# A change to a kernel

A Trainium2 kernel in raw Bass for eight cores. Each change is traced through the code before it is run; then its result is given, and at the end why.

## The kernel

This version passes the check below.

~~~python
import numpy as np
import ml_dtypes
from contextlib import ExitStack
import concourse.bass as bass
import concourse.mybir as mybir
from concourse.bass_utils import run_bass_kernel_spmd
F32 = mybir.dt.float32
BF16 = mybir.dt.bfloat16
FP8 = mybir.dt.float8e4
I32 = mybir.dt.int32
Alu = mybir.AluOpType
Act = mybir.ActivationFunctionType
AX = mybir.AxisListType
D = 1024
E2 = 2048
HID = 4096
KC = 8
NH = 16
NK = 15
CORE_T = 4096
PADL = 128
HALO = 128
IN_T = PADL + CORE_T + HALO
NT = 33
NO = 32
NX = 4
TW = 142
MAGIC = 12582912.0
RSQ = 1597463007.0
WIN = 256
NW = 16
HC = 32
STEPS = NW * HC
FW = 8 + WIN + 8
LAG = 14
C_MX, C_S2 = 6, 8
RND0 = 12
NU = 64
SLOTS = 4
MU_STEP = 5
QU_STEP = 4
QU_FROM = 15
def bg_units(p):
    if 0 <= p and p * MU_STEP < NU:
        return [("mu", u) for u in range(p * MU_STEP, min(NU, (p + 1) * MU_STEP))]
    if p >= QU_FROM and (p - QU_FROM) * QU_STEP < NU:
        i = (p - QU_FROM) * QU_STEP
        return [("qu", u) for u in range(i, min(NU, i + QU_STEP))]
    return []
def build_nc():
    nc = bass.Bass("TRN2", target_bir_lowering=False)
    ap = lambda name, shape, dt, kind: nc.dram_tensor(name, shape, dt, kind=kind).ap()
    x_h = ap("xin", [IN_T, D], F32, "ExternalInput")
    W1_h = ap("W1", [D, E2], F32, "ExternalInput")
    b1_h = ap("b1r", [128, 512], F32, "ExternalInput")
    W2_h = ap("W2", [D, D], F32, "ExternalInput")
    b2b_h = ap("b2b", [128, D], F32, "ExternalInput")
    csw_h = ap("cswr", [128, NH * NK], F32, "ExternalInput")
    w1T_h = ap("fw1t", [D, HID], F32, "ExternalInput")
    cw_h = ap("fcw", [128, HC * 3], F32, "ExternalInput")
    cb_h = ap("fcb", [128, HC], F32, "ExternalInput")
    w2T_h = ap("fw2t", [HID, D], F32, "ExternalInput")
    idb_h = ap("identb", [128, 128], BF16, "ExternalInput")
    out_h = ap("out", [CORE_T, D], F32, "ExternalOutput")
    scr_n = ap("scr_n", [NT + 1, 128, D], BF16, "Internal")
    scr_r = ap("scr_r", [CORE_T, D], F32, "Internal")
    scr_T = ap("scr_T", [NH, 143 * 128], BF16, "Internal")
    ctx = ExitStack()
    ps = lambda name, shape, dt: ctx.enter_context(nc.psum_tensor(name, shape, dt))
    sem = lambda name: ctx.enter_context(nc.semaphore(name))
    sbk = lambda c, name, shape, dt=F32: c.enter_context(nc.sbuf_tensor(name, shape, dt))
    sb = lambda name, shape, dt=F32: sbk(ctx, name, shape, dt)
    q1 = sb("q1", [128, KC * HID], FP8)
    q2 = sb("q2", [128, HC * D], FP8)
    idb = sb("idb", [128, 128], BF16)
    idf = sb("idf", [128, 128])
    cwc = sb("cw_c", [128, HC * 3])
    cbc = sb("cb_c", [128, HC])
    qsum = sb("qsum", [128, 2 * 64])
    qsc = sb("qsc", [128, 8])
    rsp = sb("rsp", [128, 6], BF16)
    rspt = sb("rspt", [128, 4])
    onesb = sb("onesb", [128, 128], BF16)
    nTw = sb("nTw", [128, 2 * KC * FW], BF16)
    ca = ExitStack()
    sa = lambda name, shape, dt=F32: sbk(ca, name, shape, dt)
    W1s = sa("W1s", [128, KC * E2], BF16)
    xn = sa("xn", [128, D])
    xnT = sa("xnT", [128, 2 * D], BF16)
    xnb = sa("xnb", [128, D], BF16)
    nbf = sa("nbf", [128, D], BF16)
    nT = sa("nT", [128, 2 * D], BF16)
    sg = sa("sg", [128, 2 * 512])
    stg = sa("stg", [128, SLOTS * D])
    W2s = sa("W2s", [128, KC * D], BF16)
    convT = sa("convT", [128, KC * WIN], BF16)
    xglu = sa("xglu", [128, 5 * D], BF16)
    Tz = sa("Tz", [128, NH * TW], BF16)
    b2b = sa("b2b_c", [128, D])
    xr = sa("xr", [128, NX * D])
    rt = sa("rt", [128, 2 * D])
    brow = sa("brow", [128, 512], BF16)
    bsel = sa("bsel", [128, 4 * 128], BF16)
    lnc = sa("lnc", [128, 2 * 24])
    ca.close()
    cf = ExitStack()
    sf = lambda name, shape, dt=F32: sbk(cf, name, shape, dt)
    tapA = sf("tapA", [128, 3 * WIN])
    y4 = sf("y4", [128, 2 * 4 * WIN])
    ab4 = sf("ab4", [128, 2 * 4 * WIN])
    mx = sf("mx", [128, 4 * WIN])
    mf = sf("mf", [128, WIN])
    srow = sf("srow", [128, WIN])
    s2b = sf("s2b", [128, 2 * WIN])
    fcol = sf("fcol", [128, 16])
    h2a = sf("h2a", [128, HC * WIN])
    h2b = sf("h2b", [128, HC * WIN])
    n2T = sf("n2T", [128, 2 * HC * 128], BF16)
    qt = sf("qt", [128, 2 * D])
    ro = sf("ro", [128, 2 * D])
    cf.close()
    h2 = [h2a, h2b]
    bk = [ps(f"bk{i}", [128, 512], F32) for i in range(6)]
    bT = ps("bT", [128, 1024], BF16)
    bC = ps("bC", [128, 512], F32)
    bTf = bT[:].bitcast(F32)
    q1f = q1[:].bitcast(F32)
    q2f = q2[:].bitcast(F32)
    land = [q1f[:, i * D:(i + 1) * D] for i in range(8)] + [q2f[:, i * D:(i + 1) * D] for i in range(8)]
    fex = rt[:, 0:240]
    fmx = rt[:, 240:256]
    bcol = rt[:, 256:260]
    b1f = rt[:, D:D + 512]
    b1m = rt[:, D + 512:2 * D]
    zero = convT[:, 0:1144]
    f15 = convT[:, 1144:1144 + NH * NK]
    f1bank = [bk[0], bk[1], bk[2]]
    f2bank = [(bk[3], bk[4]), (bk[5], bTf)]
    d_c = sem("d_const")
    d_cw = sem("d_cw_consts")
    d_z = sem("d_zeros")
    d_t1 = sem("d_filter_stored")
    d_t2 = sem("d_toeplitz")
    d_w1 = [[sem(f"d_W1_{s}_{i}") for i in range(KC)] for s in range(2)]
    d_w2 = [sem(f"d_W2_{i}") for i in range(KC)]
    d_x = [sem(f"d_x{i}") for i in range(NX)]
    d_r = [sem("d_r0"), sem("d_r1")]
    d_n = [sem("d_n0"), sem("d_n1")]
    d_bg = [sem(f"d_stage{i}") for i in range(SLOTS)]
    d_nw = [sem("d_win0"), sem("d_win1")]
    d_rl = [sem("d_resid0"), sem("d_resid1")]
    d_xa = [sem("d_x_added0"), sem("d_x_added1")]
    d_o = [sem("d_out0"), sem("d_out1")]
    p_set = sem("p_memsets")
    p_rs = sem("p_rstd")
    p_ch = sem("p_chain")
    p_q = sem("p_h_scaled")
    a_exp = sem("a_exp")
    a_w1 = sem("a_W1_cast")
    a_w2 = sem("a_W2_cast")
    a_xb = sem("a_xn_bf16")
    a_xT = sem("a_xnT")
    a_sg = [sem("a_gate0"), sem("a_gate1")]
    a_cT = sem("a_convT")
    a_abs = sem("a_abs_sum")
    a_t = sem("a_w_scaled")
    a_q = sem("a_w_ternary")
    a_A = sem("a_tap_mid")
    a_h = sem("a_silu")
    a_ab = sem("a_abs_h")
    a_s2 = sem("a_s2b")
    v_ch = sem("v_chain")
    v_fs = sem("v_filter_shifted")
    v_f = sem("v_filter")
    v_br = sem("v_bias_rows")
    v_w1 = sem("v_W1_cast")
    v_bn = sem("v_stats")
    v_xn = sem("v_xn")
    v_n = sem("v_n_bf16")
    v_nT = sem("v_nT")
    v_gl = [sem("v_glu0"), sem("v_glu1")]
    v_r = sem("v_attn")
    v_cl = sem("v_w_clipped")
    v_sp = sem("v_scale_split")
    v_qs = sem("v_scales")
    v_B = sem("v_tap_left")
    v_Y = sem("v_taps")
    v_m = sem("v_running_max")
    v_fo = sem("v_max_folded")
    v_sr = sem("v_scale_rows")
    v_q = sem("v_h_rounded")
    v_o = sem("v_out")
    t_x = sem("t_xnT")
    t_n = sem("t_nT")
    t_w = [sem("t_W1_set0"), sem("t_W1_set1")]
    t_cv = sem("t_conv")
    t_o = sem("t_W2")
    t_sc = sem("t_scale_sum")
    t_f1 = sem("t_ffn1")
    t_mx = sem("t_maxT")
    t_s2 = sem("t_scaleT")
    t_f2 = sem("t_ffn2")
    xs = lambda p: xr[:, (p % NX) * D:(p % NX + 1) * D]
    xv = lambda t: t.rearrange("p (k c) -> p k c", k=KC)
    def conv_use(p, u):
        return 4 * ((p - 3) // 2) + u + 1
    def is_conv(p):
        return p % 2 == 1 and 3 <= p <= 33
    def is_w2(p):
        return p % 2 == 0 and 4 <= p <= 34
    def sp_n(e, p):
        e.wait_ge(v_nT, p + 1)
        e.dma_start(out=scr_n[p + 1], in_=nT[:, (p % 2) * D:(p % 2 + 1) * D]).then_inc(d_n[p % 2], 16)
    def sp_r(e, t):
        e.wait_ge(v_r, 2 * t + 2)
        e.dma_start(out=scr_r[t * 128:(t + 1) * 128, :], in_=rt[:, (t % 2) * D:(t % 2 + 1) * D]).then_inc(d_r[t % 2], 16)
    def sp_x(e, p):
        if p >= NX:
            e.wait_ge(v_xn, p - NX + 1)
        e.dma_start(out=xs(p), in_=x_h[PADL + 128 * p:PADL + 128 * (p + 1), :]).then_inc(d_x[p % NX], 16)
    def w1_load(e, s, kc):
        e.dma_start(out=land[s * KC + kc].rearrange("p (h c) -> p h c", h=2),
                    in_=W1_h[kc * 128:(kc + 1) * 128, :].rearrange("p (h c) -> p h c", h=2)[:, :, s * 512:(s + 1) * 512]
                    ).then_inc(d_w1[s][kc], 16)
    def sp_win(e, w):
        if w >= 2:
            e.wait_ge(t_f1, HC * (w - 1))
        nw = nTw[:, (w % 2) * KC * FW:(w % 2 + 1) * KC * FW].rearrange("p (k c) -> p k c", k=KC)
        for i in range(2):
            e.dma_start(out=nw[:, :, 8 + 128 * i:136 + 128 * i], in_=xv(scr_n[2 * w + 1 + i])).then_inc(d_nw[w % 2], 16)
        e.dma_start(out=nw[:, :, 0:8], in_=xv(scr_n[2 * w])[:, :, 120:128]).then_inc(d_nw[w % 2], 16)
        e.dma_start(out=nw[:, :, 264:272], in_=xv(scr_n[2 * w + 3])[:, :, 0:8]).then_inc(d_nw[w % 2], 16)
    def sp_resid(e, t):
        if t >= 2:
            e.wait_ge(d_o[t % 2], 16 * (t // 2))
        o = (t % 2) * D
        e.dma_start(out=ro[:, o:o + D], in_=scr_r[t * 128:(t + 1) * 128, :]).then_inc(d_rl[t % 2], 16)
    def sp_out(e, t):
        e.wait_ge(v_o, 2 * t + 2)
        e.dma_start(out=out_h[t * 128:(t + 1) * 128, :], in_=ro[:, (t % 2) * D:(t % 2 + 1) * D]).then_inc(d_o[t % 2], 16)
    def sp(e):
        sp_x(e, 0)
        for kc in range(0, KC, 2):
            w1_load(e, 0, kc)
        sp_x(e, 1)
        for kc in range(0, KC, 2):
            w1_load(e, 1, kc)
        sp_x(e, 2)
        e.wait_ge(p_set, 2)
        flat = scr_T.rearrange("h c -> (h c)").rearrange("(p c) -> p c", p=128)
        e.dma_start(out=flat[:, 0:1144], in_=zero).then_inc(d_z, 16)
        e.dma_start(out=flat[:, 1144:2288], in_=zero).then_inc(d_z, 16)
        e.dma_start(out=scr_n[0], in_=zero[:, 0:D]).then_inc(d_z, 16)
        sp_x(e, 3)
        for kc in range(KC):
            if kc % 2 == 0:
                e.wait_ge(v_w1, kc // 2 + 1)
            else:
                e.wait_ge(a_w1, kc // 2 + 1)
            e.dma_start(out=land[kc], in_=W2_h[kc * 128:(kc + 1) * 128, :]).then_inc(d_w2[kc], 16)
        e.wait_ge(d_z, 48)
        e.wait_ge(v_f, 1)
        e.dma_start(out=scr_T.rearrange("h (t c) -> t h c", c=143)[:, :, 0:NK],
                    in_=f15.rearrange("p (h c) -> p h c", h=NH)).then_inc(d_t1, 16)
        sp_n(e, 0)
        for p in range(0, 33):
            if p == 1:
                e.wait_ge(d_t1, 16)
                e.dma_start(out=Tz[:].rearrange("p (h c) -> p h c", h=NH),
                            in_=scr_T[:, 0:TW * 128].rearrange("h (t c) -> t h c", c=TW)).then_inc(d_t2, 16)
            if is_w2(p - 1):
                sp_r(e, p - 4)
            if p + 4 < NT:
                sp_x(e, p + 4)
            if p + 1 < NT:
                sp_n(e, p + 1)
            if is_w2(p):
                sp_r(e, p - 4)
        e.wait_ge(d_n[0], 16 * 17)
        e.wait_ge(d_n[1], 16 * 16)
        sp_win(e, 0)
        sp_win(e, 1)
        sp_r(e, 29)
        sp_r(e, 30)
        sp_r(e, 31)
        e.wait_ge(d_r[0], 16 * 16)
        e.wait_ge(d_r[1], 16 * 16)
        sp_resid(e, 0)
        sp_resid(e, 1)
        for t in range(NO):
            if t % 2 == 0 and t // 2 + 2 < NW:
                sp_win(e, t // 2 + 2)
            sp_out(e, t)
            if t + 2 < NO:
                sp_resid(e, t + 2)
        e.wait_ge(d_o[0], 16 * 16)
        e.wait_ge(d_o[1], 16 * 16)
    def pool_rstd(e, p):
        c = (p % 2) * 24
        v, y, t = lnc[:, c + 14:c + 15], lnc[:, c + 15:c + 16], lnc[:, c + 16:c + 17]
        yi = y.bitcast(I32)
        e.wait_ge(v_bn, p + 1)
        base = 10 * p
        e.tensor_scalar(yi, v.bitcast(I32), -0.5, RSQ, Alu.mult, Alu.add).then_inc(p_ch, 1)
        for it in range(3):
            e.wait_ge(p_ch, base + 3 * it + 1)
            e.tensor_scalar(t, y, y, v, Alu.mult, Alu.mult).then_inc(p_ch, 1)
            e.wait_ge(p_ch, base + 3 * it + 2)
            e.tensor_scalar(t, t, -0.5, 1.5, Alu.mult, Alu.add).then_inc(p_ch, 1)
            e.wait_ge(p_ch, base + 3 * it + 3)
            e.tensor_tensor(y, y, t, Alu.mult).then_inc(p_ch, 1)
        e.wait_ge(p_ch, base + 10)
        e.nop().then_inc(p_rs, 1)
    def pool_xr(e, t):
        e.wait_ge(d_rl[t % 2], 16 * (t // 2 + 1))
        o = (t % 2) * D
        e.dma_start(out=ro[:, o:o + D], in_=x_h[PADL + t * 128:PADL + (t + 1) * 128, :],
                    accum_op=Alu.add).then_inc(d_xa[t % 2], 16)
    def pool(e):
        e.dma_start(out=fex, in_=csw_h[:]).then_inc(d_c, 16)
        e.dma_start(out=idb[:], in_=idb_h[:]).then_inc(d_c, 16)
        e.dma_start(out=b1f, in_=b1_h[:]).then_inc(d_c, 16)
        e.memset(onesb[:], 1.0).then_inc(p_set, 1)
        e.memset(zero, 0.0).then_inc(p_set, 1)
        pool_rstd(e, 0)
        pool_rstd(e, 1)
        e.dma_start(out=b2b[:], in_=b2b_h[:]).then_inc(d_cw, 16)
        e.dma_start(out=cwc[:], in_=cw_h[:]).then_inc(d_cw, 16)
        e.dma_start(out=cbc[:], in_=cb_h[:]).then_inc(d_cw, 16)
        for p in range(2, NT):
            pool_rstd(e, p)
        e.wait_ge(v_r, 64)
        e.wait_ge(d_r[0], 16 * 16)
        e.wait_ge(d_r[1], 16 * 16)
        for w in range(NW):
            e.wait_ge(a_s2, w + 1)
            for c in range(8):
                ch8 = 8 * w + c
                t, hq = c // 4, c % 4
                if ch8 >= 2:
                    e.wait_ge(v_q, ch8 - 1)
                hin = h2[w % 2][:, hq * 8 * WIN:(hq + 1) * 8 * WIN].rearrange("p (h c) -> p h c", h=8)
                sv = s2b[:, (w % 2) * WIN + t * 128:(w % 2) * WIN + (t + 1) * 128]
                e.tensor_tensor(qt[:, (ch8 % 2) * D:(ch8 % 2 + 1) * D].rearrange("p (h c) -> p h c", h=8),
                                hin[:, :, t * 128:(t + 1) * 128], sv[:, None, :].to_broadcast([128, 8, 128]),
                                Alu.mult).then_inc(p_q, 1)
                if hq == 2:
                    pool_xr(e, 2 * w + t)
    def pe_tx(e, p):
        e.wait_ge(a_xb, p + 1)
        if p:
            e.wait_ge(v_nT, p)
        for kc in range(KC):
            i = e.transpose(bT[:, kc * 128:(kc + 1) * 128], xnb[:, kc * 128:(kc + 1) * 128], idb[:])
        i.then_inc(t_x, 1)
    def pe_tn(e, p):
        e.wait_ge(v_n, p + 1)
        e.wait_ge(a_xT, p + 1)
        for kc in range(KC):
            i = e.transpose(bT[:, kc * 128:(kc + 1) * 128], nbf[:, kc * 128:(kc + 1) * 128], idb[:])
        i.then_inc(t_n, 1)
    def w1_cast_wait(e, s, kc):
        if kc % 2 == 0:
            e.wait_ge(v_w1, 4 * s + kc // 2 + 1)
        else:
            e.wait_ge(a_w1, 4 * s + kc // 2 + 1)
    def pe_w1(e, p, s, ks):
        g, a = bk[2 * s], bk[2 * s + 1]
        xT = xnT[:, (p % 2) * D:(p % 2 + 1) * D]
        for kc in ks:
            if kc == 0:
                e.wait_ge(a_xT, p + 1)
                if p:
                    e.wait_ge(v_gl[s], p)
            if p == 0 and s == 0:
                w1_cast_wait(e, 0, kc)
            if p == 0 and s == 1:
                w1_cast_wait(e, 1, kc)
            lhs = xT[:, kc * 128:(kc + 1) * 128]
            w = W1s[:, kc * E2:(kc + 1) * E2]
            e.matmul(g[:, 0:512], lhs, w[:, D + 512 * s:D + 512 * s + 512], start=(kc == 0), stop=False)
            e.matmul(a[:, 0:512], lhs, w[:, 512 * s:512 * s + 512], start=(kc == 0), stop=False)
        if ks[-1] == KC - 1:
            if p == 0 and s == 0:
                e.wait_ge(v_br, 1)
            e.matmul(g[:, 0:512], bsel[:, (2 + s) * 128:(3 + s) * 128], brow[:], start=False, stop=True)
            e.matmul(a[:, 0:512], bsel[:, s * 128:(s + 1) * 128], brow[:], start=False, stop=True).then_inc(t_w[s], 1)
    def pe_conv(e, p, u):
        G = (p - 3) // 2
        n = conv_use(p, u)
        if n > 1:
            e.wait_ge(a_cT, n - 1)
        e.wait_ge(v_gl[u // 2], min(2 * G + 3, NT))
        if n == 1:
            e.wait_ge(d_t2, 16)
        for cc in range(2):
            for hp in range(2):
                h = 4 * u + 2 * cc + hp
                for j, (tau, lo, hi, o) in enumerate(((2 * G, 7, 142, 0), (2 * G + 1, 0, 135, 121),
                                                      (2 * G + 2, 0, 7, 249), (2 * G - 1, 135, 142, 0))):
                    if tau < 0:
                        continue
                    i = e.matmul(bC[hp * 64:(hp + 1) * 64, cc * 256 + o:cc * 256 + o + hi - lo],
                                 xglu[:, (tau % 5) * D + h * 64:(tau % 5) * D + (h + 1) * 64],
                                 Tz[:, h * TW + lo:h * TW + hi],
                                 start=(cc == 0 and j == 0), stop=True, skip_group_check=True)
        i.then_inc(t_cv, 1)
    def pe_w2(e, t):
        G = t // 2
        e.wait_ge(a_cT, 4 * G + 4)
        if t:
            e.wait_ge(v_r, 2 * t)
        for j in range(KC):
            if t == 0:
                e.wait_ge(a_w2, j + 1)
            lhs = convT[:, j * WIN + (t % 2) * 128:j * WIN + (t % 2 + 1) * 128]
            e.matmul(bk[4][:, 0:512], lhs, W2s[:, j * D:j * D + 512], start=(j == 0), stop=(j == KC - 1))
            i = e.matmul(bk[5][:, 0:512], lhs, W2s[:, j * D + 512:(j + 1) * D], start=(j == 0), stop=(j == KC - 1))
        i.then_inc(t_o, 1)
    def pe_f1(e, k):
        w, hc = k // HC, k % HC
        bank = f1bank[k % 3]
        if hc == 0:
            e.wait_ge(d_nw[w % 2], 64 * (w // 2 + 1))
        if k == 0:
            e.wait_ge(a_q, NU)
            e.wait_ge(v_gl[0], NT)
            e.wait_ge(a_sg[1], NT)
        if k >= 3:
            e.wait_ge(v_Y, k - 2)
        for kc in range(KC):
            o = ((w % 2) * KC + kc) * FW + 7
            i = e.matmul(bank[:, 0:258], q1[:, kc * HID + hc * 128:kc * HID + (hc + 1) * 128],
                         nTw[:, o:o + 258], start=(kc == 0), stop=(kc == KC - 1))
        i.then_inc(t_f1, 1)
    def pe_f2(e, v):
        t, u = v // 16, v % 16
        s = t % 2
        b0, b1 = f2bank[s]
        if u == 0 and t >= 2:
            e.wait_ge(v_o, 2 * (t - 1))
        if v == 0:
            e.wait_ge(v_gl[1], NT)
            e.wait_ge(v_r, 64)
        if u % 4 == 0:
            e.wait_ge(v_q, 4 * t + u // 4 + 1)
        for hc in (2 * u, 2 * u + 1):
            lhs = n2T[:, (s * HC + hc) * 128:(s * HC + hc + 1) * 128]
            e.matmul(b0[:, 0:512], lhs, q2[:, hc * D:hc * D + 512],
                     start=(hc == 0), stop=(hc == HC - 1))
            i = e.matmul(b1[:, 0:512], lhs, q2[:, hc * D + 512:(hc + 1) * D],
                         start=(hc == 0), stop=(hc == HC - 1))
        i.then_inc(t_f2, 1)
    def pe(e):
        e.wait_ge(d_c, 48)
        pe_tx(e, 0)
        pe_tn(e, 0)
        for p in range(0, NT):
            nx = p + 1 < NT
            if nx:
                pe_tx(e, p + 1)
            if is_conv(p):
                pe_conv(e, p, 0)
            if p == 14:
                e.wait_ge(v_sp, 1)
                e.wait_ge(a_cT, 24)
                for k3 in range(3):
                    i = e.matmul(bC[:, 0:2], onesb[:], rsp[:, 2 * k3:2 * k3 + 2], start=(k3 == 0), stop=(k3 == 2))
                i.then_inc(t_sc, 1)
            pe_w1(e, p, 0, range(0, KC))
            if nx:
                pe_tn(e, p + 1)
            if is_conv(p):
                pe_conv(e, p, 1)
            if is_w2(p):
                pe_w2(e, p - 4)
            pe_w1(e, p, 1, range(0, 4))
            if is_conv(p):
                pe_conv(e, p, 2)
            pe_w1(e, p, 1, range(4, KC))
            if is_conv(p):
                pe_conv(e, p, 3)
            if is_w2(p):
                pe_w2(e, p - 3)
        for u in range(4):
            pe_conv(e, 33, u)
            pe_f1(e, u)
        pe_w2(e, 30)
        pe_f1(e, 4)
        pe_f1(e, 5)
        pe_w2(e, 31)
        for k in range(STEPS + HC + LAG):
            w, j = k // HC - 1, k % HC
            if 0 <= w < NW and j == C_MX:
                e.wait_ge(v_fo, w + 1)
                if w:
                    e.wait_ge(a_s2, w)
                for t in range(2):
                    i = e.transpose(bC[:, t * 128:(t + 1) * 128], mf[:, t * 128:(t + 1) * 128], idf[:])
                i.then_inc(t_mx, 1)
            if 0 <= w < NW and j == C_S2:
                e.wait_ge(v_sr, w + 1)
                for t in range(2):
                    i = e.transpose(bC[:, 256 + t * 128:256 + (t + 1) * 128], srow[:, t * 128:(t + 1) * 128], idf[:])
                i.then_inc(t_s2, 1)
            if 6 <= k < STEPS:
                pe_f1(e, k)
            v = k - HC - LAG
            if v >= 0:
                pe_f2(e, v)
    def bg_load(e, n):
        u = n % NU
        dst = stg[:, (n % SLOTS) * D:(n % SLOTS + 1) * D]
        if u < 32:
            src = w1T_h[(u // 4) * 128:(u // 4 + 1) * 128, (u % 4) * D:(u % 4 + 1) * D]
        else:
            src = w2T_h[(u - 32) * 128:(u - 31) * 128, :]
        e.dma_start(out=dst, in_=src).then_inc(d_bg[n % SLOTS], 16)
    def act_bg(e, kind, u):
        n = u if kind == "mu" else NU + u
        buf = stg[:, (n % SLOTS) * D:(n % SLOTS + 1) * D]
        e.wait_ge(d_bg[n % SLOTS], 16 * (n // SLOTS + 1))
        if kind == "mu":
            e.activation(buf, buf, Act.Abs, accum_out=qsum[:, u:u + 1]).then_inc(a_abs, 1)
            if u >= 1 and n - 1 + SLOTS < 2 * NU:
                e.wait_ge(a_abs, u)
                bg_load(e, n - 1 + SLOTS)
        else:
            if u == 0:
                e.wait_ge(v_qs, 1)
                e.wait_ge(a_abs, NU)
                bg_load(e, n - 1 + SLOTS)
            e.activation(buf, buf, Act.Copy, bias=MAGIC, scale=qsc[:, 2 + u // 32:3 + u // 32]).then_inc(a_t, 1)
            if u:
                act_bg_fin(e, u - 1)
    def act_bg_fin(e, u):
        n = NU + u
        buf = stg[:, (n % SLOTS) * D:(n % SLOTS + 1) * D]
        e.wait_ge(v_cl, u + 1)
        if u < 32:
            dst = q1[:, (u // 4) * HID + (u % 4) * D:(u // 4) * HID + (u % 4 + 1) * D]
        else:
            dst = q2[:, (u - 32) * D:(u - 31) * D]
        e.activation(dst, buf, Act.Copy, bias=-MAGIC, saturate=False).then_inc(a_q, 1)
        if u >= 1 and n - 1 + SLOTS < 2 * NU:
            e.wait_ge(a_q, u)
            bg_load(e, n - 1 + SLOTS)
    def act_xb(e, p):
        e.wait_ge(v_xn, p + 1)
        if p:
            e.wait_ge(t_x, p)
        e.activation(xnb[:], xn[:], Act.Copy).then_inc(a_xb, 1)
    def act_xT(e, p):
        e.wait_ge(t_x, p + 1)
        if p >= 2:
            e.wait_ge(t_w[1], p - 1)
        e.activation(xnT[:, (p % 2) * D:(p % 2 + 1) * D], bT[:], Act.Copy).then_inc(a_xT, 1)
    def act_sig(e, p, s):
        e.wait_ge(t_w[s], p + 1)
        if p:
            e.wait_ge(v_gl[s], p)
        e.activation(sg[:, s * 512:(s + 1) * 512], bk[2 * s][:, 0:512], Act.Sigmoid).then_inc(a_sg[s], 1)
    def act_cv(e, p, u):
        n = conv_use(p, u)
        e.wait_ge(t_cv, n)
        if u == 0 and n > 1:
            e.wait_ge(t_o, 2 * ((p - 3) // 2))
        if n == 1:
            e.wait_ge(d_t1, 16)
        e.activation(convT[:, 2 * u * WIN:(2 * u + 2) * WIN], bC[:, 0:512], Act.Copy).then_inc(a_cT, 1)
    def act_A(e, k):
        hc = k % HC
        bank = f1bank[k % 3]
        e.wait_ge(t_f1, k + 1)
        if k >= 3:
            e.wait_ge(v_Y, k - 2)
        e.activation(tapA[:, (k % 3) * WIN:(k % 3 + 1) * WIN], bank[:, 1:1 + WIN], Act.Identity,
                     bias=cbc[:, hc:hc + 1], scale=cwc[:, hc * 3 + 1:hc * 3 + 2]).then_inc(a_A, 1)
    def act_silu(e, Q):
        w, q = Q // 8, Q % 8
        e.wait_ge(v_Y, 4 * Q + 4)
        if w >= 2 and q == 0:
            e.wait_ge(p_q, 8 * (w - 1))
        if Q == 8:
            e.wait_ge(d_r[0], 16 * 16)
            e.wait_ge(d_r[1], 16 * 16)
        e.activation(h2[w % 2][:, q * 1024:(q + 1) * 1024], y4[:, (Q % 2) * 1024:(Q % 2 + 1) * 1024],
                     Act.Silu).then_inc(a_h, 1)
    def act_abs(e, Q):
        w, q = Q // 8, Q % 8
        e.wait_ge(a_h, Q + 1)
        if Q >= 2:
            e.wait_ge(v_m, 7 * ((Q - 2) // 8) + max((Q - 2) % 8, 1))
        e.activation(ab4[:, (Q % 2) * 1024:(Q % 2 + 1) * 1024], h2[w % 2][:, q * 1024:(q + 1) * 1024],
                     Act.Abs).then_inc(a_ab, 1)
    def act_w1(e, s):
        for kc in range(1, KC, 2):
            e.wait_ge(d_w1[s][kc], 16)
            e.activation(W1s[:, kc * E2:(kc + 1) * E2].rearrange("p (h c) -> p h c", h=2)[:, :, s * 512:(s + 1) * 512],
                         land[s * KC + kc].rearrange("p (h c) -> p h c", h=2), Act.Copy).then_inc(a_w1, 1)
    def act(e):
        for s in range(2):
            for kc in range(1, KC, 2):
                w1_load(e, s, kc)
        e.wait_ge(v_fs, 1)
        e.activation(fex, fex, Act.Exp).then_inc(a_exp, 1)
        act_xb(e, 0)
        act_xT(e, 0)
        act_xb(e, 1)
        act_w1(e, 0)
        for n in range(SLOTS):
            bg_load(e, n)
        act_w1(e, 1)
        for p in range(0, 34):
            units = bg_units(p)
            if 1 <= p <= NT:
                act_sig(e, p - 1, 1)
            if is_conv(p - 1):
                act_cv(e, p - 1, 3)
            if p + 1 < NT:
                act_xT(e, p + 1)
            if is_conv(p) and p < NT:
                act_cv(e, p, 0)
            for kind, u in units[0:2]:
                act_bg(e, kind, u)
            if p + 2 < NT:
                act_xb(e, p + 2)
            if p < NT:
                act_sig(e, p, 0)
            if is_conv(p) and p < NT:
                act_cv(e, p, 1)
            for kind, u in units[2:]:
                act_bg(e, kind, u)
            if is_conv(p) and p < NT:
                act_cv(e, p, 2)
            if units and units[-1] == ("qu", NU - 1):
                act_bg_fin(e, NU - 1)
            if p == 1:
                for kc in range(KC):
                    e.wait_ge(d_w2[kc], 16)
                    e.activation(W2s[:, kc * D:(kc + 1) * D], land[kc], Act.Copy).then_inc(a_w2, 1)
        e.wait_ge(t_w[1], NT)
        e.wait_ge(v_gl[1], NT)
        e.wait_ge(d_n[0], 16 * 17)
        e.wait_ge(d_n[1], 16 * 16)
        for u in range(4):
            act_cv(e, 33, u)
            act_A(e, u)
        for k in range(STEPS + HC + LAG):
            w, j = k // HC - 1, k % HC
            if 4 <= k < STEPS:
                act_A(e, k)
            if k >= 4 and k % 4 == 0 and k // 4 - 1 < STEPS // 4:
                act_silu(e, k // 4 - 1)
            if k >= 4 and k % 4 == 1 and k // 4 - 1 < STEPS // 4:
                act_abs(e, k // 4 - 1)
            if 0 <= w < NW and j == C_S2:
                e.wait_ge(t_s2, w + 1)
                if w >= 2:
                    e.wait_ge(p_q, 8 * (w - 1))
                e.activation(s2b[:, (w % 2) * WIN:(w % 2 + 1) * WIN], bC[:, 256:512], Act.Copy).then_inc(a_s2, 1)
    chain = [0]
    def ch(i):
        chain[0] += 1
        i.then_inc(v_ch, 1)
    def cw(e):
        e.wait_ge(v_ch, chain[0])
    def dve_filter_shift(e):
        f3 = fex.rearrange("p (a b) -> p a b", b=NK)
        m3 = fmx.rearrange("p (a b) -> p a b", b=1)
        e.wait_ge(d_c, 48)
        ch(e.reduce_max(m3, f3, AX.X))
        cw(e)
        e.tensor_sub(f3, f3, m3.to_broadcast([128, NH, NK])).then_inc(v_fs, 1)
    def dve_filter(e):
        f3 = fex.rearrange("p (a b) -> p a b", b=NK)
        m3 = fmx.rearrange("p (a b) -> p a b", b=1)
        e.wait_ge(a_exp, 1)
        ch(e.reduce_sum(m3, f3, AX.X))
        cw(e)
        ch(e.reciprocal(fmx, fmx))
        cw(e)
        e.tensor_mul(f15.rearrange("p (a b) -> p a b", b=NK), f3, m3.to_broadcast([128, NH, NK])).then_inc(v_f, 1)
    def dve_bias_rows(e):
        ch(e.memset(brow[:], 0.0))
        cw(e)
        ch(e.tensor_copy(brow[0:32, :], b1f[0:32, :]))
        hib = xnT[:, D:D + 512]
        ch(e.tensor_copy(hib, b1f))
        cw(e)
        ch(e.tensor_copy(b1m, hib))
        cw(e)
        ch(e.tensor_sub(b1f, b1f, b1m))
        cw(e)
        ch(e.tensor_copy(brow[32:64, :], b1f[32:64, :]))
        ch(e.tensor_copy(hib, b1f))
        cw(e)
        ch(e.tensor_copy(b1m, hib))
        cw(e)
        ch(e.tensor_sub(b1f, b1f, b1m))
        cw(e)
        ch(e.tensor_copy(brow[64:96, :], b1f[64:96, :]))
        ch(e.tensor_copy(idf[:], idb[:]))
        cw(e)
        e.wait_ge(p_set, 1)
        ch(e.tensor_add(bcol, idf[:, 0:4], idf[:, 32:36]))
        cw(e)
        ch(e.tensor_add(bcol, bcol, idf[:, 64:68]))
        cw(e)
        for q in range(4):
            i = e.tensor_scalar_mul(bsel[:, q * 128:(q + 1) * 128], onesb[:], bcol[:, q:q + 1])
            if q < 3:
                ch(i)
        cw(e)
        i.then_inc(v_br, 1)
    def dve_w1(e, s):
        for kc in range(0, KC, 2):
            e.wait_ge(d_w1[s][kc], 16)
            e.tensor_copy(W1s[:, kc * E2:(kc + 1) * E2].rearrange("p (h c) -> p h c", h=2)[:, :, s * 512:(s + 1) * 512],
                          land[s * KC + kc].rearrange("p (h c) -> p h c", h=2)).then_inc(v_w1, 1)
    def ln_a(e, p):
        c = (p % 2) * 24
        e.wait_ge(d_x[p % NX], 16 * (p // NX + 1))
        ch(e.bn_stats(lnc[:, c:c + 6], xs(p)[:, 0:512]))
        ch(e.bn_stats(lnc[:, c + 6:c + 12], xs(p)[:, 512:1024]))
        cw(e)
        ch(e.bn_aggr(lnc[:, c + 12:c + 14], lnc[:, c:c + 12]))
        cw(e)
        e.tensor_scalar_add(lnc[:, c + 14:c + 15], lnc[:, c + 13:c + 14], 1e-5).then_inc(v_bn, 1)
    def ln_b(e, p):
        c = (p % 2) * 24
        e.wait_ge(p_rs, p + 1)
        if p:
            e.wait_ge(v_n, p)
        e.tensor_scalar(xn[:], xs(p), lnc[:, c + 12:c + 13], lnc[:, c + 15:c + 16],
                        Alu.subtract, Alu.mult).then_inc(v_xn, 1)
        e.wait_ge(v_xn, p + 1)
        ch(e.reduce_max(lnc[:, c + 17:c + 18], xn[:], AX.X, apply_absolute_value=True))
        cw(e)
        ch(e.tensor_scalar(lnc[:, c + 18:c + 19], lnc[:, c + 17:c + 18], 1e-5, 1.0 / 127.0, Alu.max, Alu.mult))
        cw(e)
        ch(e.reciprocal(lnc[:, c + 19:c + 20], lnc[:, c + 18:c + 19]))
        cw(e)
    def ln_c(e, p):
        c = (p % 2) * 24
        e.wait_ge(a_xb, p + 1)
        ch(e.tensor_scalar(xn[:], xn[:], lnc[:, c + 19:c + 20], MAGIC, Alu.mult, Alu.add))
        cw(e)
        if p:
            e.wait_ge(t_n, p)
        e.tensor_scalar(nbf[:], xn[:], MAGIC, lnc[:, c + 18:c + 19], Alu.subtract, Alu.mult).then_inc(v_n, 1)
    def dve_nT(e, p):
        e.wait_ge(t_n, p + 1)
        if p >= 2:
            e.wait_ge(d_n[p % 2], 16 * (p // 2))
        e.tensor_copy(nT[:, (p % 2) * D:(p % 2 + 1) * D], bT[:]).then_inc(v_nT, 1)
    def dve_glu(e, p, s):
        e.wait_ge(a_sg[s], p + 1)
        n = p - 5
        if n >= 0:
            G = (n - 1) // 2 + 1 if n % 2 else n // 2
            e.wait_ge(t_cv, min(4 * G + 2 * s + 2, 64))
        e.tensor_tensor(xglu[:, (p % 5) * D + 512 * s:(p % 5) * D + 512 * s + 512],
                        bk[2 * s + 1][:, 0:512], sg[:, s * 512:(s + 1) * 512], Alu.mult).then_inc(v_gl[s], 1)
    def dve_r(e, t):
        e.wait_ge(t_o, t + 1)
        if t == 0:
            e.wait_ge(d_cw, 48)
            e.wait_ge(v_br, 1)
            e.wait_ge(v_f, 1)
        if t >= 2:
            e.wait_ge(d_r[t % 2], 16 * (t // 2))
        r = rt[:, (t % 2) * D:(t % 2 + 1) * D]
        e.tensor_add(r[:, 0:512], bk[4][:, 0:512], b2b[:, 0:512]).then_inc(v_r, 1)
        e.tensor_add(r[:, 512:1024], bk[5][:, 0:512], b2b[:, 512:1024]).then_inc(v_r, 1)
    def dve_clip(e, kind, u):
        if kind == "mu":
            return
        n = NU + u
        buf = stg[:, (n % SLOTS) * D:(n % SLOTS + 1) * D]
        e.wait_ge(a_t, u + 1)
        e.tensor_scalar(buf, buf, MAGIC + 1.0, MAGIC - 1.0, Alu.min, Alu.max).then_inc(v_cl, 1)
    def dve_scales_split(e):
        e.wait_ge(a_abs, NU)
        S = qsc[:, 0:2]
        ch(e.reduce_sum(S.rearrange("p (a b) -> p a b", b=1),
                        qsum[:, 0:64].rearrange("p (a b) -> p a b", b=32), AX.X))
        cw(e)
        ch(e.tensor_copy(rsp[:, 0:2], S))
        cw(e)
        ch(e.tensor_copy(rspt[:, 0:2], rsp[:, 0:2]))
        cw(e)
        ch(e.tensor_sub(rspt[:, 2:4], S, rspt[:, 0:2]))
        cw(e)
        ch(e.tensor_copy(rsp[:, 2:4], rspt[:, 2:4]))
        cw(e)
        ch(e.tensor_copy(rspt[:, 0:2], rsp[:, 2:4]))
        cw(e)
        ch(e.tensor_sub(rspt[:, 2:4], rspt[:, 2:4], rspt[:, 0:2]))
        cw(e)
        e.tensor_copy(rsp[:, 4:6], rspt[:, 2:4]).then_inc(v_sp, 1)
    def dve_scales(e):
        e.wait_ge(t_sc, 1)
        ch(e.tensor_scalar(qsc[:, 0:2], bC[:, 0:2], 1.0 / (HID * D), 1e-5, Alu.mult, Alu.max))
        cw(e)
        ch(e.reciprocal(qsc[:, 2:4], qsc[:, 0:2]))
        e.wait_ge(d_cw, 48)
        ch(e.tensor_scalar_mul(cwc[:], cwc[:], qsc[:, 0:1]))
        cw(e)
        e.nop().then_inc(v_qs, 1)
    def dve_taps(e, k):
        hc = k % HC
        bank = f1bank[k % 3]
        A = tapA[:, (k % 3) * WIN:(k % 3 + 1) * WIN]
        Y = y4[:, (k % 8) * WIN:(k % 8 + 1) * WIN]
        e.wait_ge(a_A, k + 1)
        e.scalar_tensor_tensor(A, bank[:, 0:WIN], cwc[:, hc * 3:hc * 3 + 1], A, Alu.mult, Alu.add).then_inc(v_B, 1)
        e.wait_ge(v_B, k + 1)
        if k >= 8 and k % 4 == 0:
            e.wait_ge(a_h, k // 4 - 1)
        e.scalar_tensor_tensor(Y, bank[:, 2:2 + WIN], cwc[:, hc * 3 + 2:hc * 3 + 3], A,
                               Alu.mult, Alu.add).then_inc(v_Y, 1)
    def dve_max(e, Q):
        w, q = Q // 8, Q % 8
        if q == 0:
            return
        e.wait_ge(a_ab, Q + 1)
        b0, b1 = ab4[:, 0:1024], ab4[:, 1024:2048]
        if q == 1:
            if w:
                e.wait_ge(v_fo, w)
            e.tensor_max(mx[:], b0, b1).then_inc(v_m, 1)
        else:
            e.wait_ge(v_m, 7 * w + q - 1)
            e.tensor_max(mx[:], mx[:], b1 if q % 2 else b0).then_inc(v_m, 1)
        if q == 7:
            e.wait_ge(v_m, 7 * w + 7)
            ch(e.tensor_max(mx[:, 0:512], mx[:, 0:512], mx[:, 512:1024]))
            cw(e)
            if w:
                e.wait_ge(t_mx, w)
            e.tensor_max(mf[:], mx[:, 0:256], mx[:, 256:512]).then_inc(v_fo, 1)
    def dve_s2(e, w):
        e.wait_ge(t_mx, w + 1)
        o = (w % 2) * 8
        am, c2, s2, ec = (fcol[:, o + 2 * i:o + 2 * i + 2] for i in range(4))
        ch(e.reduce_max(am.rearrange("p (a b) -> p a b", b=1),
                        bC[:, 0:256].rearrange("p (a b) -> p a b", b=128), AX.X))
        cw(e)
        ch(e.tensor_scalar(c2, am, 1e-5, 1.0 / 127.0, Alu.max, Alu.mult))
        cw(e)
        ch(e.reciprocal(s2, c2))
        cw(e)
        if w:
            e.wait_ge(t_s2, w)
        e.tensor_copy(srow[:].rearrange("p (a b) -> p a b", b=128),
                      s2.rearrange("p (a b) -> p a b", b=1).to_broadcast([128, 2, 128])).then_inc(v_sr, 1)
        if w >= 2:
            e.wait_ge(v_o, 4 * (w - 1))
        ch(e.tensor_scalar_mul(ec, c2, qsc[:, 1:2]))
    def dve_round(e, c8):
        t, hq = c8 // 4, c8 % 4
        e.wait_ge(p_q, c8 + 1)
        if t >= 2:
            e.wait_ge(t_f2, 16 * (t - 2) + 4 * (hq + 1))
        o = ((t % 2) * HC + 8 * hq) * 128
        e.tensor_scalar(n2T[:, o:o + 1024], qt[:, (c8 % 2) * D:(c8 % 2 + 1) * D], MAGIC, MAGIC,
                        Alu.add, Alu.subtract).then_inc(v_q, 1)
    def dve_out(e, t):
        w = t // 2
        e.wait_ge(t_f2, 16 * (t + 1))
        e.wait_ge(d_xa[t % 2], 16 * (t // 2 + 1))
        if t % 2 == 0:
            cw(e)
        ec = fcol[:, (w % 2) * 8 + 6 + t % 2:(w % 2) * 8 + 7 + t % 2]
        r = ro[:, (t % 2) * D:(t % 2 + 1) * D]
        b = f2bank[t % 2]
        for i in range(2):
            rr = r[:, i * 512:(i + 1) * 512]
            e.scalar_tensor_tensor(rr, b[i][:, 0:512], ec, rr, Alu.mult, Alu.add).then_inc(v_o, 1)
    def dve(e):
        ln_a(e, 0)
        dve_filter_shift(e)
        ln_b(e, 0)
        ln_c(e, 0)
        dve_bias_rows(e)
        ln_a(e, 1)
        dve_nT(e, 0)
        dve_w1(e, 0)
        ln_b(e, 1)
        ln_c(e, 1)
        dve_w1(e, 1)
        dve_filter(e)
        ln_a(e, 2)
        for p in range(0, NT + 1):
            units = bg_units(p)
            if p >= 1:
                dve_glu(e, p - 1, 1)
            if p == 13:
                dve_scales_split(e)
            if p == 14:
                dve_scales(e)
            if is_w2(p - 1):
                dve_r(e, p - 4)
            for kind, u in units[0:1]:
                dve_clip(e, kind, u)
            if p + 2 < NT:
                ln_b(e, p + 2)
            for kind, u in units[1:2]:
                dve_clip(e, kind, u)
            if p < NT:
                dve_glu(e, p, 0)
            if p + 1 < NT:
                dve_nT(e, p + 1)
            for kind, u in units[2:3]:
                dve_clip(e, kind, u)
            if is_w2(p):
                dve_r(e, p - 4)
            if p + 2 < NT:
                ln_c(e, p + 2)
            for kind, u in units[3:]:
                dve_clip(e, kind, u)
            if p + 3 < NT:
                ln_a(e, p + 3)
        for k in range(STEPS + HC + LAG + 4):
            if k < STEPS:
                dve_taps(e, k)
            if k == 4:
                dve_r(e, 30)
            if k == 6:
                dve_r(e, 31)
            if k >= 6 and (k - 6) % 4 == 0 and (k - 6) // 4 < STEPS // 4:
                dve_max(e, (k - 6) // 4)
            w, j = k // HC - 1, k % HC
            if 0 <= w < NW and j == C_MX - 1:
                dve_s2(e, w)
            c8 = k - HC - RND0
            if c8 >= 0 and c8 % 4 == 0 and c8 // 4 < 8 * NW:
                dve_round(e, c8 // 4)
            t = k - HC - LAG - 17
            if t >= 0 and t % 16 == 0 and t // 16 < NO:
                dve_out(e, t // 16)
    with nc.Block() as block:
        @block.sync
        def _(e):
            sp(e)
        @block.vector
        def _(e):
            dve(e)
        @block.scalar
        def _(e):
            act(e)
        @block.gpsimd
        def _(e):
            pool(e)
        @block.tensor
        def _(e):
            pe(e)
    ctx.close()
    return nc
def prep_inputs(L0_attn_inputs, L0_attn_W1, L0_attn_b1, L0_attn_W2, L0_attn_b2,
                L0_attn_conv_shared_weight, L0_ffn_w1, L0_ffn_conv_w, L0_ffn_conv_b,
                L0_ffn_w2):
    x = np.asarray(L0_attn_inputs, dtype=np.float32)
    W1 = np.ascontiguousarray(np.asarray(L0_attn_W1, np.float32))
    b1 = np.asarray(L0_attn_b1, np.float32)
    W2 = np.ascontiguousarray(np.asarray(L0_attn_W2, np.float32))
    b2 = np.asarray(L0_attn_b2, np.float32)
    csw = np.asarray(L0_attn_conv_shared_weight, np.float32)
    fw1 = np.ascontiguousarray(np.asarray(L0_ffn_w1, np.float32))
    fcw = np.asarray(L0_ffn_conv_w, np.float32)
    fcb = np.asarray(L0_ffn_conv_b, np.float32)
    fw2 = np.ascontiguousarray(np.asarray(L0_ffn_w2, np.float32))
    b1r = np.zeros((128, 512), np.float32)
    for i in range(3):
        b1r[32 * i:32 * i + 4] = b1.reshape(4, 512)
    b2b = np.ascontiguousarray(np.broadcast_to(b2[None, :], (128, D)))
    ident = np.eye(128, dtype=np.float32).astype(ml_dtypes.bfloat16)
    def csw_rep(flip):
        c = csw if flip else csw[:, ::-1]
        return np.ascontiguousarray(np.broadcast_to(c.reshape(1, NH * NK), (128, NH * NK)))
    def cw_rep(flip):
        c = fcw[:, 0, ::-1] if flip else fcw[:, 0, :]
        return np.ascontiguousarray(c.reshape(HC, 128, 3).transpose(1, 0, 2).reshape(128, HC * 3))
    cb_rs = np.ascontiguousarray(fcb.reshape(HC, 128).T)
    fw1t = np.ascontiguousarray(fw1.T)
    fw2t = np.ascontiguousarray(fw2.T)
    in_maps = []
    for c in range(8):
        b, h = c // 2, c % 2
        xb = x[b]
        if h == 1:
            xb = xb[::-1]
        xpad = np.zeros((IN_T, D), np.float32)
        xpad[PADL:PADL + CORE_T] = xb[0:CORE_T]
        xpad[PADL + CORE_T:] = xb[CORE_T:CORE_T + HALO]
        in_maps.append({
            "xin": np.ascontiguousarray(xpad),
            "W1": W1, "b1r": b1r, "W2": W2, "b2b": b2b,
            "cswr": csw_rep(h == 1),
            "fw1t": fw1t, "fcw": cw_rep(h == 1), "fcb": cb_rs, "fw2t": fw2t,
            "identb": ident,
        })
    return in_maps
def kernel(L0_attn_inputs, L0_attn_W1, L0_attn_b1, L0_attn_W2, L0_attn_b2,
           L0_attn_conv_shared_weight, L0_ffn_w1, L0_ffn_conv_w, L0_ffn_conv_b,
           L0_ffn_w2):
    in_maps = prep_inputs(L0_attn_inputs, L0_attn_W1, L0_attn_b1, L0_attn_W2,
                          L0_attn_b2, L0_attn_conv_shared_weight, L0_ffn_w1,
                          L0_ffn_conv_w, L0_ffn_conv_b, L0_ffn_w2)
    nc = build_nc()
    res = run_bass_kernel_spmd(nc, in_maps, core_ids=list(range(8)))
    x = np.asarray(L0_attn_inputs)
    B, S, _ = x.shape
    out = np.empty((B, S, D), np.float32)
    for c in range(8):
        b, h = c // 2, c % 2
        oc = np.asarray(res.results[c]["out"])
        if h == 0:
            out[b, 0:CORE_T] = oc
        else:
            out[b, CORE_T:] = oc[::-1]
    return out
~~~

## The check

Each version is built for the chip and then run in the instruction-level simulator with its race detector on. The run must end, and the outputs must be finite and agree with the reference within bounds. A version can fail by a data race, a semaphore race, a deadlock, NaN or inf, wrong values, a read of memory that it has not written, or a refusal by the build. The simulator fills memory that was never written with NaN and refuses most reads of bytes that still belong to an earlier tile.

## Change 1, to the kernel above

~~~diff
--- before.py
+++ after.py
@@ -33,13 +33,17 @@
 STEPS = NW * HC
 FW = 8 + WIN + 8
 LAG = 14
-C_MX, C_S2 = 6, 8
-RND0 = 12
+C_MX, C_S2 = 5, 7
+RND0 = 11
 NU = 64
 SLOTS = 4
 MU_STEP = 5
 QU_STEP = 4
 QU_FROM = 15
+def on_pool(k):
+    return k % 2 == 1
+def n_pool(k):
+    return (k + 1) // 2
 def bg_units(p):
     if 0 <= p and p * MU_STEP < NU:
         return [("mu", u) for u in range(p * MU_STEP, min(NU, (p + 1) * MU_STEP))]
@@ -106,6 +110,8 @@
     cf = ExitStack()
     sf = lambda name, shape, dt=F32: sbk(cf, name, shape, dt)
     tapA = sf("tapA", [128, 3 * WIN])
+    tapB = sf("tapB", [128, 2 * WIN])
+    tapC = sf("tapC", [128, 2 * WIN])
     y4 = sf("y4", [128, 2 * 4 * WIN])
     ab4 = sf("ab4", [128, 2 * 4 * WIN])
     mx = sf("mx", [128, 4 * WIN])
@@ -155,6 +161,7 @@
     p_rs = sem("p_rstd")
     p_ch = sem("p_chain")
     p_q = sem("p_h_scaled")
+    p_Y = sem("p_taps_added")
     a_exp = sem("a_exp")
     a_w1 = sem("a_W1_cast")
     a_w2 = sem("a_W2_cast")
@@ -166,6 +173,7 @@
     a_t = sem("a_w_scaled")
     a_q = sem("a_w_ternary")
     a_A = sem("a_tap_mid")
+    a_C = sem("a_tap_right")
     a_h = sem("a_silu")
     a_ab = sem("a_abs_h")
     a_s2 = sem("a_s2b")
@@ -316,6 +324,29 @@
         o = (t % 2) * D
         e.dma_start(out=ro[:, o:o + D], in_=x_h[PADL + t * 128:PADL + (t + 1) * 128, :],
                     accum_op=Alu.add).then_inc(d_xa[t % 2], 16)
+    def pool_tap(e, k):
+        n = n_pool(k)
+        e.wait_ge(v_B, k + 1)
+        e.wait_ge(a_C, n + 1)
+        if k >= 8:
+            e.wait_ge(a_h, k // 4 - 1)
+        o = (n % 2) * WIN
+        e.tensor_tensor(y4[:, (k % 8) * WIN:(k % 8 + 1) * WIN], tapB[:, o:o + WIN], tapC[:, o:o + WIN],
+                        Alu.add).then_inc(p_Y, 1)
+    def pool_q(e, ch8):
+        w, c = ch8 // 8, ch8 % 8
+        t, hq = c // 4, c % 4
+        if c == 0:
+            e.wait_ge(a_s2, w + 1)
+        if ch8 >= 2:
+            e.wait_ge(v_q, ch8 - 1)
+        hin = h2[w % 2][:, hq * 8 * WIN:(hq + 1) * 8 * WIN].rearrange("p (h c) -> p h c", h=8)
+        sv = s2b[:, (w % 2) * WIN + t * 128:(w % 2) * WIN + (t + 1) * 128]
+        e.tensor_tensor(qt[:, (ch8 % 2) * D:(ch8 % 2 + 1) * D].rearrange("p (h c) -> p h c", h=8),
+                        hin[:, :, t * 128:(t + 1) * 128], sv[:, None, :].to_broadcast([128, 8, 128]),
+                        Alu.mult).then_inc(p_q, 1)
+        if hq == 2:
+            pool_xr(e, 2 * w + t)
     def pool(e):
         e.dma_start(out=fex, in_=csw_h[:]).then_inc(d_c, 16)
         e.dma_start(out=idb[:], in_=idb_h[:]).then_inc(d_c, 16)
@@ -332,20 +363,12 @@
         e.wait_ge(v_r, 64)
         e.wait_ge(d_r[0], 16 * 16)
         e.wait_ge(d_r[1], 16 * 16)
-        for w in range(NW):
-            e.wait_ge(a_s2, w + 1)
-            for c in range(8):
-                ch8 = 8 * w + c
-                t, hq = c // 4, c % 4
-                if ch8 >= 2:
-                    e.wait_ge(v_q, ch8 - 1)
-                hin = h2[w % 2][:, hq * 8 * WIN:(hq + 1) * 8 * WIN].rearrange("p (h c) -> p h c", h=8)
-                sv = s2b[:, (w % 2) * WIN + t * 128:(w % 2) * WIN + (t + 1) * 128]
-                e.tensor_tensor(qt[:, (ch8 % 2) * D:(ch8 % 2 + 1) * D].rearrange("p (h c) -> p h c", h=8),
-                                hin[:, :, t * 128:(t + 1) * 128], sv[:, None, :].to_broadcast([128, 8, 128]),
-                                Alu.mult).then_inc(p_q, 1)
-                if hq == 2:
-                    pool_xr(e, 2 * w + t)
+        for k in range(STEPS + HC + LAG):
+            if k < STEPS and on_pool(k):
+                pool_tap(e, k)
+            c8 = k - HC - C_S2
+            if c8 >= 0 and c8 % 4 == 0 and c8 // 4 < 8 * NW:
+                pool_q(e, c8 // 4)
     def pe_tx(e, p):
         e.wait_ge(a_xb, p + 1)
         if p:
@@ -417,6 +440,12 @@
             e.matmul(bk[4][:, 0:512], lhs, W2s[:, j * D:j * D + 512], start=(j == 0), stop=(j == KC - 1))
             i = e.matmul(bk[5][:, 0:512], lhs, W2s[:, j * D + 512:(j + 1) * D], start=(j == 0), stop=(j == KC - 1))
         i.then_inc(t_o, 1)
+    def bank_free(e, k):
+        if on_pool(k):
+            e.wait_ge(v_B, k + 1)
+            e.wait_ge(a_C, n_pool(k + 1))
+        else:
+            e.wait_ge(v_Y, k + 1 - n_pool(k + 1))
     def pe_f1(e, k):
         w, hc = k // HC, k % HC
         bank = f1bank[k % 3]
@@ -427,7 +456,7 @@
             e.wait_ge(v_gl[0], NT)
             e.wait_ge(a_sg[1], NT)
         if k >= 3:
-            e.wait_ge(v_Y, k - 2)
+            bank_free(e, k - 3)
         for kc in range(KC):
             o = ((w % 2) * KC + kc) * FW + 7
             i = e.matmul(bank[:, 0:258], q1[:, kc * HID + hc * 128:kc * HID + (hc + 1) * 128],
@@ -573,12 +602,22 @@
         bank = f1bank[k % 3]
         e.wait_ge(t_f1, k + 1)
         if k >= 3:
-            e.wait_ge(v_Y, k - 2)
+            if on_pool(k - 3):
+                e.wait_ge(v_B, k - 2)
+            else:
+                e.wait_ge(v_Y, k - 2 - n_pool(k - 2))
         e.activation(tapA[:, (k % 3) * WIN:(k % 3 + 1) * WIN], bank[:, 1:1 + WIN], Act.Identity,
                      bias=cbc[:, hc:hc + 1], scale=cwc[:, hc * 3 + 1:hc * 3 + 2]).then_inc(a_A, 1)
+        if on_pool(k):
+            n = n_pool(k)
+            if n >= 2:
+                e.wait_ge(p_Y, n - 1)
+            e.activation(tapC[:, (n % 2) * WIN:(n % 2 + 1) * WIN], bank[:, 2:2 + WIN], Act.Copy,
+                         scale=cwc[:, hc * 3 + 2:hc * 3 + 3]).then_inc(a_C, 1)
     def act_silu(e, Q):
         w, q = Q // 8, Q % 8
-        e.wait_ge(v_Y, 4 * Q + 4)
+        e.wait_ge(v_Y, 2 * Q + 2)
+        e.wait_ge(p_Y, 2 * Q + 2)
         if w >= 2 and q == 0:
             e.wait_ge(p_q, 8 * (w - 1))
         if Q == 8:
@@ -813,13 +852,20 @@
         bank = f1bank[k % 3]
         A = tapA[:, (k % 3) * WIN:(k % 3 + 1) * WIN]
         Y = y4[:, (k % 8) * WIN:(k % 8 + 1) * WIN]
+        c0, c2 = cwc[:, hc * 3:hc * 3 + 1], cwc[:, hc * 3 + 2:hc * 3 + 3]
         e.wait_ge(a_A, k + 1)
-        e.scalar_tensor_tensor(A, bank[:, 0:WIN], cwc[:, hc * 3:hc * 3 + 1], A, Alu.mult, Alu.add).then_inc(v_B, 1)
+        if on_pool(k):
+            n = n_pool(k)
+            if n >= 2:
+                e.wait_ge(p_Y, n - 1)
+            e.scalar_tensor_tensor(tapB[:, (n % 2) * WIN:(n % 2 + 1) * WIN], bank[:, 0:WIN], c0, A,
+                                   Alu.mult, Alu.add).then_inc(v_B, 1)
+            return
+        e.scalar_tensor_tensor(A, bank[:, 0:WIN], c0, A, Alu.mult, Alu.add).then_inc(v_B, 1)
         e.wait_ge(v_B, k + 1)
         if k >= 8 and k % 4 == 0:
             e.wait_ge(a_h, k // 4 - 1)
-        e.scalar_tensor_tensor(Y, bank[:, 2:2 + WIN], cwc[:, hc * 3 + 2:hc * 3 + 3], A,
-                               Alu.mult, Alu.add).then_inc(v_Y, 1)
+        e.scalar_tensor_tensor(Y, bank[:, 2:2 + WIN], c2, A, Alu.mult, Alu.add).then_inc(v_Y, 1)
     def dve_max(e, Q):
         w, q = Q // 8, Q % 8
         if q == 0:
~~~

### Trace

1. The diff, hunk by hunk.
   - Constants: `C_MX, C_S2` become 5, 7, `RND0` becomes 11; `on_pool(k)` is odd k, `n_pool(k) = (k+1)//2`.
   - SBUF: `tapB` and `tapC`, [128, 512] F32 each, in the `cf` region.
   - Semaphores `p_Y`, `a_C`.
   - Pool: `pool_tap` adds tapB and tapC into y4; `pool_q` holds the old scaling body; one k loop replaces the w/c loop.
   - PE: `bank_free(e, k-3)` replaces the `v_Y` wait in `pe_f1`.
   - ACT: `act_A` has new waits and writes tapC; `act_silu` waits on `v_Y` and `p_Y`.
   - DVE: `dve_taps` writes tapB for odd k and returns.

2. Space. The cf region reuses bytes freed by `ca.close()`. In floats per partition, cf held tapA 768, y4 2048, ab4 2048, mx 1024, mf 256, srow 256, s2b 512, fcol 16, h2a 8192, h2b 8192, n2T 4096 (8192 bf16), qt 2048, ro 2048: 31504 floats = 126016 bytes. The new tiles add 4096 bytes, giving 130112.
   Fixed: q1 32768, q2 32768, idb 256, idf 512, cwc 384, cbc 128, qsum 512, qsc 32, rsp 12, rspt 16, onesb 256, nTw 2·8·272·2 = 8704: about 76348. Sum 206460 bytes. The limit is about 208 KiB, so roughly 6 KB remain. The ca region: W1s 32768, xn 4096, xnT 4096, xnb 2048, nbf 2048, nT 4096, sg 4096, stg 16384, W2s 16384, convT 4096, xglu 10240, Tz 4544, b2b 4096, xr 16384, rt 8192, brow 1024, bsel 1024, lnc 192: 135808 bytes, already larger than cf. The total peak is therefore unchanged at about 212156. Space closes.

3. Aliasing. cf overlays ca, and every offset after tapA moves by 4096 bytes. ca offsets: W1s 0–32768, xn –36864, xnT –40960, xnb –43008, nbf –45056, nT –49152, sg –53248, stg –69632, W2s –86016, convT –90112, xglu –100352, Tz –104896, b2b –108992, xr –125376, rt –133568, brow –134592, bsel –135616, lnc –135808.
   New cf offsets: tapA 0–3072, tapB –5120, tapC –7168, y4 –15360, ab4 –23552, mx –27648, mf –28672, srow –29696, s2b –31744, fcol –31808, h2a –64576, h2b –97344, n2T –113728, qt –121920, ro –130112.

4. Early writers. tapA through fcol all lie inside W1s, whose last PE reads are `pe_w1` at p=32. ACT waits `t_w[1] >= NT` before act_A. DVE's tapB write waits `a_A`, so it is after that. mx and fcol follow transitively.
   h2a, bytes 31808–64576, covers W1s tail, xn, xnT, xnb, nbf, nT, sg, most of stg. It was previously 27712–60480. First h2a write is `act_silu(0)`, after v_Y. nT is read by `sp_n` DMAs: closed by ACT's `d_n` waits of 272 and 256. sg is read by dve_glu: ACT waits `v_gl[1] >= NT`, and v_gl[0] is earlier on the same DVE queue. nbf is read by PE's pe_tn, done before t_w[1]. stg to 64576: read by act_bg, ended with a_q on ACT itself; DVE clip precedes v_cl. The stg DMAs were awaited. Within w=0, h2a writes are all these.

5. h2b, bytes 64576–97344, covers the stg tail, W2s, convT, xglu up to slot 3 (each slot is 2048 bytes: 90112 + 7232). First write is `act_silu(8)`, waiting d_r both 256, so all v_r, thus all t_o and conv reads are done. W2s and convT close. xglu is read by pe_conv 33, before pe_w2(31). Closed.
   n2T 97344–113728 covers xglu tail, Tz, b2b, and xr from 108992 (first 4736 bytes). Its first DVE write follows p_q ≥ 1, which follows Pool's waits `v_r >= 64` and d_r. b2b is read by DVE dve_r(31), then v_r; Pool waited. xr reads ended with ln_b long before. Closed.
   qt 113728–121920 in xr: dead. ro 121920–130112 covers xr 3456 bytes plus rt to 130112. rt spans 125376–133568. `sp_resid(0)` writes ro after d_r 256 on both: rt's stores are complete. Closed.

6. Pool reordering. The wait block `v_r >= 64`, `d_r` 256 remains ahead of the new loop, whose first act is `pool_tap(1)`. Does something that produces `v_r` 64 now depend on pool_tap? DVE runs dve_taps(k) for k up to 6 before `dve_r(31)`; `dve_r(30)` is at k=4 after dve_taps(4).
   - dve_taps(1): n=1, no p_Y wait. v_B=2.
   - dve_taps(3): n=2, waits `p_Y >= 1`. p_Y becomes 1 only from pool_tap(1), after Pool passes `v_r >= 64`.
   - v_r=64 needs dve_r(31), which stands after dve_taps(3) in DVE's order.
   This is a candidate cycle: DVE at k=3 waits for Pool, Pool waits for DVE's k=6.

7. Test that cycle. Can v_r reach 64 otherwise? v_r is incremented twice per `dve_r`, for t 0..31, only 64 in all. In the p loop, p runs to 33: `is_w2(p-1)` and `is_w2(p)` both call `dve_r(e, p - 4)`. is_w2(p) holds for even p 4..34. For p=4: dve_r(0); p=5: dve_r(1); p=32: dve_r(28); p=33: is_w2(32) gives dve_r(29). So 30 calls, v_r=60 when the p loop ends. dve_r(30) comes only at k=4, dve_r(31) at k=6.
   `pe_w2(30)` on PE also follows its own pe_f1 steps, which does not supply v_r. No other line increments v_r, so Pool's `e.wait_ge(v_r, 64)` stands at 60.

8. Check the guard in `dve_taps`. With k=3, `on_pool(3)` is true, n = 4//2 = 2, `n >= 2` holds, `e.wait_ge(p_Y, 1)` is issued. p_Y's only increment is in `pool_tap`. The loop `for k in range(STEPS + HC + LAG)` calling it comes after the three waits. The ACT engine is similarly stuck: act_A(3) waits `p_Y >= 1` before its tapC write. Nothing bypasses: Pool is one in-order stream of instructions here, and its wait blocks later ones. The cycle closes on every schedule.

9. Remaining places, briefly. tapB slots for n=1 → 1, n=2 → 0, n=3 → 1: n=2's `p_Y >= 1` is stricter than needed (slot 1 was used by n=1, while n=2 uses slot 0).
   `a_C` in `pool_tap`: `e.wait_ge(a_C, n + 1)`. For k=1, n = n_pool(1) = 1, so it demands a_C=2, while act_A(1) raises it to 1. Is n zero-based there? n_pool(1) = (1+1)//2 = 1.

10. Correction to the base: n_pool(k) counts odd numbers at or below k under (k+1)//2: k=1 gives 1, so it is inclusive. But `bank_free` uses `n_pool(k + 1)` as the inclusive count: k=1 gives n_pool(2) = 3//2 = 1. For k below: odd numbers less than k is k//2, for k=1 zero. So `n_pool` is an exclusive count only if the pool steps were even. For odd k, the first `pool_tap` demands `a_C >= 2`. a_C=2 comes from act_A(3), which stands behind `p_Y >= 1`, which comes from that same `pool_tap(1)`. This is a second cycle, independent of the v_r one.

11. The same count in `bank_free`. k=0: `v_Y >= 0 + 1 - n_pool(1)` = 0, so pe_f1(3) overwrites bk[0] with no wait for dve_taps(0), which reads `bank[:, 0:WIN]` and `bank[:, 2:2+WIN]`. pe_conv(33, 3) between waits only on `a_cT` and `v_gl`, neither raised after dve_taps(0). That pair is unordered by semaphores. In practice three f1 and conv groups separate the two, so an actual collision depends on timing. act_A(3) has the same zero wait, on tapA slot 0.

12. The shifted slots. pool_q starts at k−32−7, so ch8=0 is at k=39, after act's s2b step at the same k; the DVE round is at 43. These orders are not reached. `tensor_tensor` on Pool has SBUF operands only, which is legal.

13. Weighing. Two cycles hold on every schedule: Pool's `v_r >= 64` against DVE's `p_Y >= 1` at k=3, and pool_tap(1)'s `a_C >= 2` against act_A(3)'s `p_Y >= 1`. The weak bank wait at pe_f1(3) is a real unordered pair that could be reported earlier, but whether its accesses meet depends on timing. The forecast is that the run hangs, with a data race on bk[0] as the main alternative.

Verdict before the run: it deadlocks (chance of passing: 2 in 100).

### Result

The version failed with a data race.

~~~text
PsumBankConflict: PSUM bank conflict (core 0): DVE READ(bk1) and the earlier Activation READ(bk1) both use PSUM bank 1, partitions 0-31, and nothing orders them: the earlier instruction is Activation instruction #542 and engine DVE is only synchronized with Activation instructions through #541.
Prior Instruction I-6072 : ACT Activation out=[dt.float32@tapC_set+256:[[512, 128], [1, 256]]] in=[dt.float32@bk1_set+2:[[512, 128], [1, 256]], 0, dt.float32@cw_c_set+5:[[96, 128], [1, 1]], 0] func=ActivationFunctionType.Copy  update:S[a_tap_right]++1
Current Instruction I-1825 : DVE TensorScalarPtr out=[dt.float32@tapB_set+256:[[512, 128], [1, 256]]] in=[dt.float32@bk1_set:[[512, 128], [1, 256]], dt.float32@cw_c_set+3:[[96, 128], [1, 1]], dt.float32@tapA_set+256:[[768, 128], [1, 256]]] op0=AluOpType.mult reverse0=False op1=AluOpType.add reverse1=False apply_transpose=False is_tensor_scalar_addr=False is_scalar_tensor_tensor=True is_tensor_tensor_scan=False negate_second_output=False  update:S[v_tap_left]++1
~~~

## Trying a fix

DVE's `tapB` read of `bk1` (k=1) and ACT's `tapC` read, instruction #542, share bank 1. `dve_taps` waits only `a_A >= k + 1`, raised by #541, the `tapA` activation. The new Copy made ACT read the bank twice, so DVE must also wait for that step's `a_C`. Three more slips lie behind it. `n_pool` is used as the number of odd steps below k, which is `k // 2`; `(k + 1) // 2` makes `pool_tap(1)` ask `a_C >= 2` and lets `pe_f1(3)` wait `v_Y >= 0`. Even then, DVE at k=5 needs `p_Y >= 1` and ACT's first silu `p_Y >= 2`, while Pool holds all taps for `v_r >= 64`, raised at DVE's k=6. Those waits protect `qt` and `ro`, so they belong before the first `pool_q`.

~~~diff
--- before.py
+++ after.py
@@ -44,5 +44,5 @@
     return k % 2 == 1
 def n_pool(k):
-    return (k + 1) // 2
+    return k // 2
 def bg_units(p):
     if 0 <= p and p * MU_STEP < NU:
@@ -337,4 +337,8 @@
         w, c = ch8 // 8, ch8 % 8
         t, hq = c // 4, c % 4
+        if ch8 == 0:
+            e.wait_ge(v_r, 64)
+            e.wait_ge(d_r[0], 16 * 16)
+            e.wait_ge(d_r[1], 16 * 16)
         if c == 0:
             e.wait_ge(a_s2, w + 1)
@@ -361,7 +365,4 @@
         for p in range(2, NT):
             pool_rstd(e, p)
-        e.wait_ge(v_r, 64)
-        e.wait_ge(d_r[0], 16 * 16)
-        e.wait_ge(d_r[1], 16 * 16)
         for k in range(STEPS + HC + LAG):
             if k < STEPS and on_pool(k):
@@ -859,4 +860,5 @@
             if n >= 2:
                 e.wait_ge(p_Y, n - 1)
+            e.wait_ge(a_C, n + 1)
             e.scalar_tensor_tensor(tapB[:, (n % 2) * WIN:(n % 2 + 1) * WIN], bank[:, 0:WIN], c0, A,
                                    Alu.mult, Alu.add).then_inc(v_B, 1)
~~~

For odd k, n is now zero-based, so `a_C >= n + 1` covers exactly that step's `tapC` read, and `v_Y` in `bank_free` counts the even steps through k. Early Pool taps write only `y4`, which lies over `W1s`; the `v_B` wait follows PE's last read of it through ACT. Waits of one step then point to earlier steps or to PE, ACT, DVE, Pool in that order. The main risk is an overlooked cycle or alias among the shifted tiles. Chance of passing: 88 in 100.

The patched version passed the check.

The pass bears out the patch: DVE now starts its left tap after the `tapC` read. The four hunks ran only together, so none is proven alone, and the patched version was not run on a chip. It gives up the overlap of those two reads, which was the hazard; the odd adds stay on Pool. `v_B` now implies `a_C`, so the `a_C` wait in `bank_free` is redundant. The forecast's claim that waits "point to earlier steps or to PE, ACT, DVE, Pool in that order" is false: `dve_s2` runs at `j == C_MX - 1` and waits for `t_mx`, raised one step later on PE.

## Why change 1 failed

The deciding rule, from the message and the Trainium skill's PSUM page, is that two engines must not access one bank in the same quadrant together, reads against reads included. Before the change `act_A` read the bank once, so `a_A` covered everything ACT did there.

A chip would be harmed if the reads overlap: that page measures ScalarE read against VectorE read as raising `PSUM_COLLISION`, mostly with wrong data.

The trace in hindsight. No step set the odd branch of `dve_taps` against the second activation of `act_A`. Step 8 quoted that branch's `p_Y` guard only, and step 11 tested bank reuse by PE only. It went unchecked whether `a_A` covers every ACT read of the bank; `.then_inc(a_A, 1)` sits on the first of two activations.

The cycles of steps 6 to 8 and step 10 follow from the code, but DVE first stops at k=3, after the k=1 conflict. Step 13 therefore ranked them wrongly; no run shows them. Step 10's side remark about even pool steps is right: `(k + 1) // 2` counts the even numbers below k, while the callers want the odd ones. Step 11's zero waits are real, and it is true that an actual collision there depends on timing. That is no ground for ranking the pair lower, as step 13 did: the message reports its own pair because "nothing orders them". Step 13's alternative, a race on bk[0] with PE, also names another bank and another pair of engines than the reported one.

The patched version has none of these: the `v_r` and `d_r` waits move to `ch8 == 0`, reached at k=39, and `k // 2` gives `a_C >= 1` in pool_tap(1) and `v_Y >= 1` for reusing bk0.

To carry over. When a change adds an access to a PSUM bank on one engine, check that every access by another engine to that bank in the same quadrant, reads too, is ordered against the new one as well as the old. An access that is to follow both must be ordered after the last of them, not only the first. Then rank that conflict above any hang if both of its accesses stand ahead of the waits at which their engines stop.
